# A change to a kernel

A Trainium2 kernel in raw Bass for eight cores. Each change is traced through the code before it is run; then its result is given, and at the end why.

## The inputs

The reference program's inputs, by name, type and shape, before any split over the cores:

~~~text
L0_attn_x: float32 [8, 2048, 1024]
L0_attn_time_decay: float32 [1024]
L0_attn_time_first: float32 [1024]
L0_attn_time_mix_k: float32 [1, 1, 1024]
L0_attn_time_mix_v: float32 [1, 1, 1024]
L0_attn_time_mix_r: float32 [1, 1, 1024]
L0_attn_W_k: float32 [1024, 1024]
L0_attn_W_v: float32 [1024, 1024]
L0_attn_W_r: float32 [1024, 1024]
L0_attn_W_o: float32 [1024, 1024]
L0_ffn_wqkv: float32 [2, 1024, 1536]
L0_ffn_q_scale: float32 [2, 64]
L0_ffn_k_scale: float32 [2, 64]
L0_ffn_wo: float32 [2, 512, 1024]
L0_ffn_ln_g: float32 [2, 1024]
L0_ffn_ln_b: float32 [2, 1024]
L0_ffn_w1: float32 [2, 1024, 5460]
L0_ffn_b1: float32 [2, 5460]
L0_ffn_w2: float32 [2, 2730, 1024]
L0_ffn_b2: float32 [2, 1024]
~~~

## The kernel

This version passes the check below. Parts that the changes do not touch are left out, as marked.

~~~python
import math
import numpy as np
from contextlib import ExitStack
import concourse.bass as bass
import concourse.mybir as mybir
from concourse.bass_utils import run_bass_kernel_spmd
F32 = mybir.dt.float32
BF16 = mybir.dt.bfloat16
AF = mybir.ActivationFunctionType
ALU = mybir.AluOpType
AX = mybir.AxisListType
T = 2048
# ... lines 13 to 24 left out
NT = T // 128
NPS = 4 * NF
NEG = -1.0e30
RING = 8
# ... lines 29 to 73 left out
        self.sem = sem
# ... lines 75 to 77 left out
    def tick(self, *name):
        self.n += 1
        if name:
            self.table[name] = self.n
        return 1
    def at(self, *name):
        return self.table.get(name, 1) if self.dry else self.table[name]
# ... lines 85 to 91 left out
def build(nc):
# ... lines 93 to 115 left out
    with es:
        sem = lambda nm: es.enter_context(nc.semaphore(nm))
        pe_done, dve_done, act_done, pool_done = (
            Done(sem("pe_done")), Done(sem("dve_done")),
            Done(sem("act_done")), Done(sem("pool_done")))
# ... lines 121 to 130 left out
        yt_in = [[sem(f"yt{l}{k}_in") for k in range(4)] for l in range(2)]
# ... lines 132 to 197 left out
        class Attn:
            def __init__(self, l):
# ... lines 200 to 205 left out
                self.KR = asb("KR", [128, 4, RING, 128], BF16)
                self.VR = asb("VR", [128, RING, 512], BF16)
# ... lines 208 to 211 left out
                self.QKB = asb("QKB", [128, 2, 1024], BF16)
                self.PRB = asb("PRB", [128, 2, 2, 640], BF16)
                self.PTB = asb("PTB", [128, 2, 2, 640], BF16)
                self.OTK = asb("OTK", [128, 2, 512], BF16)
                self.OF = asb("OF", [128, 2, 4, 128], BF16)
                self.YT = asb("YT", [128, 4, D], BF16)
                self.HQ = asb("HQ", [128, 2, CH, 128], BF16)
                self.RT = asb("RT", [128, 2, 4, 256], F32)
                self.QKS = asb("QKS", [128, 256], F32)
                self.SS = asb("SS", [128, 2, 16], F32)
                self.RN = asb("RN", [128, 4, 16], F32)
                self.MX = asb("MX", [128, 2, 2], F32)
                self.NB = asb("NB", [128, 2, 2], F32)
                self.SM = asb("SM", [128, 2, 8], F32)
                self.RC = asb("RC", [128, 2, 8], F32)
                self.YR = asb("YR", [128, 3, D], F32)
                self.PS = pa.enter_context(
                    nc.psum_tensor(f"psa_l{l}", [128, 4096], F32))
                pa.close()
            def bank(self, b):
                return self.PS[:, 512 * b:512 * b + 512]
            def slot(self, hp):
                return 1536 if hp == 3 else 0
            def score(self, hp):
                return self.PS[:, self.slot(hp):self.slot(hp) + 1280]
            def spare(self, hp):
                o = self.slot(hp) + 1280
                return self.PS[:, o:o + 256].bitcast(BF16)
            def qkv(self, n, i):
                return self.bank(i if n == 0 else 3 + i)
# ... lines 242 to 248 stand in the diff
                return self.bank(7)
        class Ffn:
            def __init__(self, l):
                pb = ExitStack()
                bsb = lambda nm, shp, dty: pb.enter_context(
                    nc.sbuf_tensor(nm + f"_l{l}", shp, dty))
                self.W1G = [None] * 6
                for g in (4, 5, 0, 1, 2, 3):
                    self.W1G[g] = bsb(f"W1G{g}", [128, CH, 1024 if g < 5 else 512], BF16)
                self.W2P = bsb("W2P", [128, NJ, 1024], BF16)
                self.HACT = bsb("HACT", [128, NJ, FT], BF16)
                self.HB = bsb("HB", [128, CH, FT], BF16)
                self.ZN = bsb("ZN", [128, 4, D], BF16)
                self.YL = bsb("YL", [128, 2, D], F32)
                self.YS = bsb("YS", [128, 3, D], F32)
                self.B2 = bsb("B2B", [128, D], F32)
                self.GE = bsb("GE", [128, 2, FT], BF16)
                self.X1 = bsb("X1T", [128, 2, D], BF16)
                self.BS = bsb("BS", [128, 4, 12], F32)
                self.MV = bsb("MV", [128, 4, 4], F32)
                ps = lambda nm, w, dty: pb.enter_context(
                    nc.psum_tensor(f"{nm}_l{l}", [128, w], dty))
                self.BA = [ps(f"ba{i}", 512, F32) for i in range(2)]
                self.BG = [ps(f"bg{i}", 512, F32) for i in range(2)]
                self.BY = [ps(f"by{i}", 512, F32) for i in range(2)]
                self.TP = [ps(f"tp{i}", 1024, BF16) for i in range(2)]
                pb.close()
        A, F = [], []
        for l in range(2):
            A.append(Attn(l))
# ... lines 279 to 295 left out
        for t_ in range(NT):
            ROT[rot_t(t_)] = ("ht", t_)
# ... lines 298 to 317 left out
        def out_pe(pe, g):
# ... lines 319 to 324 left out
            for half in range(2):
                for kc in range(CH):
                    i = pe.matmul(PO[:, 512 * half:512 * half + 512],
                                  WKVR[:, bb % 2, kc, tc * 128:tc * 128 + 128],
                                  WO[:, kc, 512 * half:512 * half + 512],
                                  start=(kc == 0), stop=(kc == CH - 1))
                i.then_inc(pe_done.sem, pe_done.tick("o", g, half))
# ... lines 332 to 346 left out
                    if p == 0:
                        pe.wait_ge(dve_done.sem, dve_done.at("mix", 1, b))
                    if b == 0 and p % 2 == 0:
                        pe.wait_ge(wv_in[p // 2], 16)
                    for j in range(2):
                        rot_free_pe(pe, rot_v(ps, j))
                        gemm_pe(pe, rot(rot_v(ps, j)), WV, XV, 2 * p + j, "v", ps, j)
                    if p == 0:
                        pe.wait_ge(dve_done.sem, dve_done.at("mix", 2, b))
                    if b == 0 and p % 2 == 0:
                        pe.wait_ge(wr_in[p // 2], 16)
                    for j in range(2):
                        rot_free_pe(pe, rot_r(ps, j))
                        gemm_pe(pe, rot(rot_r(ps, j)), WR, XR, 2 * p + j, "r", ps, j)
                    if ps + 5 < NT:
                        tr_pe(pe, ps + 5)
                if 0 <= ps - 5 < NT:
                    out_pe(pe, ps - 5)
        def window(n):
            ch = []
            for kk in range(5):
                c = n - 4 + kk
                if c < 0:
                    continue
                mask = "maskA" if kk == 0 else "maskB" if kk == 4 else None
                ch.append((c % RING, mask))
            return ch
# ... lines 374 to 390 stand in the diff
                elif n > 2:
                    pe.wait_ge(act_done.sem, act_done.at("ex", l, n - 3, 3, 1))
            for kc in range(CH):
                i = pe.matmul(R.qkv(n, w), R.HQ[:, n % 2, kc, :],
                              R.WQKV[:, kc, 512 * w:512 * w + 512],
                              start=(kc == 0), stop=(kc == CH - 1))
            i.then_inc(pe_done.sem, pe_done.tick("g" + "qkv"[w], l, n))
        def qk_tr(pe, dst, src):
            for c in range(4):
                i = pe.transpose(dst[:, c * 128:c * 128 + 128],
                                 src[:, c * 128:c * 128 + 128], cbf("ident"))
            return i
        def score_pe(pe, l, n, hp):
            R = A[l]
            S = R.score(hp)
            ch = window(n)
            if hp == 0:
                pe.wait_ge(act_done.sem, act_done.at("kr", l, n))
# ... lines 409 to 434 stand in the diff
            for h in range(2):
                i0 = 0
                while i0 < len(ch):
                    i1 = i0 + 1
                    while (i1 < len(ch) and ch[i1][0] == ch[i1 - 1][0] + 1
                           and (640 * h + 128 * i1) % 512):
                        i1 += 1
                    c0, c1 = 640 * h + 128 * i0, 640 * h + 128 * i1
                    masked = [m for m in range(i0, i1) if ch[m][1]]
                    i = pe.matmul(S[:, c0:c1], R.QZ[:, h, hp, n % 3, :],
                                  R.KR[:, hp, ch[i0][0]:ch[i0][0] + i1 - i0, :],
                                  start=True, stop=not masked)
                    for m in masked:
                        cm = 640 * h + 128 * m
                        i = pe.matmul(S[:, cm:cm + 128], cbf("ident"), cbf(ch[m][1]),
                                      start=False, stop=m == masked[-1])
                    i0 = i1
            i.then_inc(pe_done.sem, pe_done.tick("s", l, n, hp))
        def ptr_pe(pe, l, n, hp, h):
            R = A[l]
            nk = len(window(n))
            u = 4 * n + hp
            pe.wait_ge(act_done.sem, act_done.at("ex", l, n, hp, h))
            if h:
                pe.wait_ge(act_done.sem, act_done.at("pt", l, n, hp, 0))
            elif u:
                pe.wait_ge(dve_done.sem, dve_done.at("pt", l, (u - 1) // 4, (u - 1) % 4, 1))
                if hp == 1 and n:
                    pe.wait_ge(act_done.sem, act_done.at("of", l, n - 1))
            for kk in range(nk):
                i = pe.transpose(R.ptr()[:, kk * 128:kk * 128 + 128],
                                 R.PRB[:, u % 2, h, kk * 128:kk * 128 + 128],
                                 cbf("ident"))
            i.then_inc(pe_done.sem, pe_done.tick("tp", l, n, hp, h))
        def pv_pe(pe, l, n, hp):
            R = A[l]
            ch = window(n)
            if hp == 0:
# ... lines 473 to 479 stand in the diff
                else:
                    pe.wait_ge(dve_done.sem, dve_done.at("pt", l, n, hp, 1))
                hh = 2 * hp + h
                for kk in range(len(ch)):
                    i = pe.matmul(R.o()[:, hh * 64:hh * 64 + 64],
                                  R.PTB[:, hp % 2, h, kk * 128:kk * 128 + 128],
                                  R.VR[:, ch[kk][0], hh * 64:hh * 64 + 64],
                                  start=(kk == 0), stop=(kk == len(ch) - 1))
            i.then_inc(pe_done.sem, pe_done.tick("pv", l, n, hp))
        def ot_pe(pe, l, n):
            R = A[l]
            pe.wait_ge(dve_done.sem, dve_done.at("on", l, n))
            pe.wait_ge(dve_done.sem, dve_done.at("pt", l, n + 1, 0, 1) if n + 1 < NT
# ... lines 493 to 498 stand in the diff
                pe.wait_ge(act_done.sem, act_done.at("of", l, n))
                if n + 3 < NT:
                    pe.wait_ge(dve_done.sem, dve_done.at("t2", l, n + 3, 1))
                    pe.wait_ge(act_done.sem, act_done.at("sq", l, n + 3, 0))
                else:
                    pe.wait_ge(act_done.sem, act_done.at("ex", l, n if n + 1 == NT else n, 3, 1))
            for kc in range(4):
                i = pe.matmul(R.wo(half), R.OF[:, n % 2, kc, :],
                              R.WOF[:, kc, half * 512:half * 512 + 512],
                              start=(kc == 0), stop=(kc == 3))
            i.then_inc(pe_done.sem, pe_done.tick("wo", l, n, half))
        def attn_pe(pe, l):
            R = A[l]
            for n in range(3):
                hq_pe(pe, l, n)
            pe.wait_ge(wa_in[l], 32)
            for n in range(2):
                for w in range(3):
                    qkv_pe(pe, l, n, w)
            pe.wait_ge(pool_done.sem, pool_done.at("qb", l, 0))
            qk_tr(pe, R.ptr()[:, 0:512], R.QKB[:, 0, 0:512])
            pe.wait_ge(dve_done.sem, dve_done.at("kb", l, 0))
            qk_tr(pe, R.ptr()[:, 512:1024], R.QKB[:, 0, 512:1024]
                  ).then_inc(pe_done.sem, pe_done.tick("qkt", l, 0))
            score_pe(pe, l, 0, 0)
            for n in range(NT):
                ahead = n + 2 < NT
                if ahead:
                    qkv_pe(pe, l, n + 2, 0)
                if n:
                    pv_pe(pe, l, n - 1, 3)
                ptr_pe(pe, l, n, 0, 0)
                ptr_pe(pe, l, n, 0, 1)
                score_pe(pe, l, n, 1)
                if ahead:
                    qkv_pe(pe, l, n + 2, 1)
                if n:
                    ot_pe(pe, l, n - 1)
                if ahead:
                    qkv_pe(pe, l, n + 2, 2)
                pv_pe(pe, l, n, 0)
# ... lines 540 to 551 stand in the diff
                ptr_pe(pe, l, n, 2, 1)
                if n + 1 < NT:
                    score_pe(pe, l, n + 1, 0)
                ptr_pe(pe, l, n, 3, 0)
                pv_pe(pe, l, n, 2)
                ptr_pe(pe, l, n, 3, 1)
            pv_pe(pe, l, NT - 1, 3)
            ot_pe(pe, l, NT - 1)
            wo_pe(pe, l, NT - 1, 0)
            wo_pe(pe, l, NT - 1, 1)
        def zt_pe(pe, l, fb, p):
            R = F[l]
            pe.wait_ge(dve_done.sem, dve_done.at("zn", l, fb, 2 * p + 1))
            for half in range(2):
                if fb or p:
                    pe.wait_ge(dve_done.sem,
                               dve_done.at("hb", l, fb if p else fb - 1, 1 - p, half))
                for tt in range(2):
                    for cc in range(4):
                        c = half * 4 + cc
                        i = pe.transpose(
                            R.TP[half][:, cc * 256 + tt * 128:cc * 256 + tt * 128 + 128],
                            R.ZN[:, 2 * p + tt, c * 128:c * 128 + 128], cbf("ident"))
                i.then_inc(pe_done.sem, pe_done.tick("zt", l, fb, p, half))
        def ffn_pe(pe, l):
            R = F[l]
            zt_pe(pe, l, 0, 0)
            zt_pe(pe, l, 0, 1)
            for fb in range(NF):
                pe.wait_ge(dve_done.sem, dve_done.at("hb", l, fb, 1, 1))
                for j in range(NJ):
# ... lines 583 to 589 left out
                    for bank, s_ in ((R.BG[jp], 2 * j + 1), (R.BA[jp], 2 * j)):
                        for kc in range(CH):
                            i = pe.matmul(bank[:],
# ... lines 593 to 600 left out
                for tc in range(4):
                    for half in range(2):
                        first = tc == 0 and half == 0
# ... lines 604 to 607 left out
                        elif fb or tc:
                            pe.wait_ge(dve_done.sem,
                                       dve_done.at("ys", l, fb, tc - 1, half) if tc
                                       else dve_done.at("ys", l, fb - 1, 3, 1))
                        for j in range(NJ):
                            if first and j >= NJ - 2:
                                pe.wait_ge(dve_done.sem, dve_done.at("hact", l, fb, j))
                            i = pe.matmul(R.BY[half][:],
                                          R.HACT[:, j, tc * 128:tc * 128 + 128],
                                          R.W2P[:, j, half * 512:half * 512 + 512],
                                          start=(j == 0), stop=(j == NJ - 1))
                        i.then_inc(pe_done.sem, pe_done.tick("w2", l, fb, tc, half))
# ... lines 620 to 656 left out
        def dx_v(v, b):
            v.wait_ge(act_done.sem, act_done.at("ht", 4 * b + 3))
# ... lines 659 to 774 left out
                p = ps % 4
                g = ps - 6
                if ps < NPS:
                    decay_v(v, ps)
                if 0 <= g < NT:
                    ln2_v(v, g)
                if 1 <= ps <= NPS:
                    wkv_v(v, ps - 1)
                if ps + 6 < NT:
                    ln1_v(v, ps + 6)
                last = p == 3 and ps + 1 < NPS
                if last:
                    dx_v(v, ps // 4 + 1)
                if 0 <= g < NT and not last:
                    z_v(v, g)
                if ps < NPS:
                    state_v(v, ps)
                if last:
                    mix_v(v, 0, ps // 4 + 1)
                    if 0 <= g < NT:
                        z_v(v, g)
                    mix_v(v, 1, ps // 4 + 1)
                    mix_v(v, 2, ps // 4 + 1)
        def hq_v(v, l, n):
            R = A[l]
            v.wait_ge(pe_done.sem, pe_done.at("ht", l, n))
            if n >= 2:
# ... lines 802 to 808 stand in the diff
            qk = R.qkv(n, w).rearrange("p (h d) -> p h d", h=8)
            t1 = R.T1[:, p, 512 * w:512 * w + 512].rearrange("p (h d) -> p h d", h=8)
            t2 = R.T2[:, p, 512 * w:512 * w + 512].rearrange("p (h d) -> p h d", h=8)
            rt = R.RT[:, n // 4 % 2, n % 4, :].rearrange("p (s w d) -> p s w d", s=2, w=2)
            v.wait_ge(pe_done.sem, pe_done.at("g" + "qkv"[w], l, n))
            if w == 0:
                v.wait_ge(pool_done.sem, pool_done.at("rt", l, n // 4))
                if n >= 2:
                    v.wait_ge(pool_done.sem, pool_done.at("ka", l, n - 2))
                    v.wait_ge(dve_done.sem, dve_done.at("kb", l, n - 2))
            v.wait_ge(act_done.sem, act_done.at("sq", l, n, w))
            v.tensor_tensor(t1, qk, rt[:, 0, w].unsqueeze(1).to_broadcast([128, 8, 64]),
                            ALU.mult).then_inc(dve_done.sem, dve_done.tick())
            v.tensor_tensor(t2[:, :, 0:32], qk[:, :, 32:64],
                            rt[:, 1, w, 0:32].unsqueeze(1).to_broadcast([128, 8, 32]),
                            ALU.mult).then_inc(dve_done.sem, dve_done.tick())
            v.tensor_tensor(t2[:, :, 32:64], qk[:, :, 0:32],
                            rt[:, 1, w, 32:64].unsqueeze(1).to_broadcast([128, 8, 32]),
                            ALU.mult).then_inc(dve_done.sem, dve_done.tick("t2", l, n, w))
        def ss_v(v, l, n):
            R = A[l]
            v.wait_ge(act_done.sem, act_done.at("sq", l, n, 1))
            if n >= 2:
                v.wait_ge(act_done.sem, act_done.at("rn", l, n - 2))
            v.reduce_sum(R.SS[:, n % 2, :], R.SQ[:].rearrange("p (h d) -> p h d", h=16),
                         axis=AX.X).then_inc(dve_done.sem, dve_done.tick("sr", l, n))
            v.wait_ge(dve_done.sem, dve_done.at("sr", l, n))
            v.tensor_scalar_max(R.SS[:, n % 2, :], R.SS[:, n % 2, :], 1e-24
                                ).then_inc(dve_done.sem, dve_done.tick("ss", l, n))
        def kb_v(v, l, n):
            R = A[l]
# ... lines 840 to 847 stand in the diff
                            ALU.mult
                            ).then_inc(dve_done.sem, dve_done.tick("kb", l, n))
        def max_v(v, l, n, hp):
            R = A[l]
            u = 4 * n + hp
            nk = 128 * len(window(n))
            v.wait_ge(pe_done.sem, pe_done.at("s", l, n, hp))
            if u >= 2:
                v.wait_ge(act_done.sem, act_done.at("ex", l, (u - 2) // 4, (u - 2) % 4, 1))
                v.wait_ge(dve_done.sem, dve_done.at("nb", l, (u - 2) // 4, (u - 2) % 4))
            v.reduce_max(R.MX[:, u % 2, :],
                         R.score(hp).rearrange("p (h k) -> p h k", h=2)[:, :, 0:nk],
                         axis=AX.X, negate=True
                         ).then_inc(dve_done.sem, dve_done.tick("mx", l, n, hp))
            v.wait_ge(dve_done.sem, dve_done.at("mx", l, n, hp))
            v.tensor_tensor(R.NB[:, u % 2, :], R.MX[:, u % 2, :],
                            R.RN[:, n % 4, 2 * hp:2 * hp + 2], ALU.mult
                            ).then_inc(dve_done.sem, dve_done.tick("nb", l, n, hp))
        def pt_v(v, l, n, hp):
            R = A[l]
            nk = 128 * len(window(n))
            u = 4 * n + hp
            v.wait_ge(pe_done.sem, pe_done.at("tp", l, n, hp, 1))
            if u >= 2:
                v.wait_ge(pe_done.sem, pe_done.at("pv", l, (u - 2) // 4, (u - 2) % 4))
            v.tensor_copy(R.PTB[:, u % 2, 1, 0:nk], R.ptr()[:, 0:nk]
                          ).then_inc(dve_done.sem, dve_done.tick("pt", l, n, hp, 1))
        def on_v(v, l, n):
            R = A[l]
            v.wait_ge(act_done.sem, act_done.at("ex", l, n, 3, 1))
# ... lines 878 to 884 left out
                            R.o().rearrange("p (h d) -> p h d", h=8),
                            R.RC[:, n % 2, :].unsqueeze(2).to_broadcast([128, 8, 64]),
                            ALU.mult
                            ).then_inc(dve_done.sem, dve_done.tick("on", l, n))
        def ya_v(v, l, n, half):
            R = A[l]
            if half == 0:
                v.wait_ge(yr_in[l][n % 3], 16 * (n // 3 + 1))
            v.wait_ge(pe_done.sem, pe_done.at("wo", l, n, half))
            yr = R.YR[:, n % 3, half * 512:half * 512 + 512]
            v.tensor_tensor(yr, yr, R.wo(half), ALU.add
                            ).then_inc(dve_done.sem, dve_done.tick("ya", l, n, half))
        def attn_v(v, l):
            for n in range(3):
                hq_v(v, l, n)
                if n < 2:
                    rope_v(v, l, n, 0)
                    rope_v(v, l, n, 1)
                    ss_v(v, l, n)
            kb_v(v, l, 0)
            kb_v(v, l, 1)
            max_v(v, l, 0, 0)
            for n in range(NT):
                ahead = n + 2 < NT
                if n:
                    on_v(v, l, n - 1)
                pt_v(v, l, n, 0)
# ... lines 912 to 927 stand in the diff
                    ss_v(v, l, n + 2)
                if n + 1 < NT:
                    max_v(v, l, n + 1, 0)
                pt_v(v, l, n, 3)
                if ahead:
                    kb_v(v, l, n + 2)
            on_v(v, l, NT - 1)
            ya_v(v, l, NT - 1, 0)
            ya_v(v, l, NT - 1, 1)
        def lnstat_v(v, R, src, k, *name):
            for h in range(2):
                v.wait_ge(dve_done.sem, dve_done.n)
                v.bn_stats(R.BS[:, k, 6 * h:6 * h + 6], src[:, 512 * h:512 * h + 512]
                           ).then_inc(dve_done.sem, dve_done.tick())
            v.wait_ge(dve_done.sem, dve_done.n)
            v.bn_aggr(R.MV[:, k, 0:2], R.BS[:, k, :]
                      ).then_inc(dve_done.sem, dve_done.tick(*name))
        def zs_v(v, l, fb, p):
            R = F[l]
            for k in range(2):
                v.wait_ge(yl_in[l][k], 32 * (2 * fb + p + 1))
                lnstat_v(v, R, R.YL[:, k, :], k, "zv", l, fb, 2 * p + k)
        def zn_v(v, l, fb, p):
            R = F[l]
            v.wait_ge(act_done.sem, act_done.at("zr", l, fb, p))
            if fb:
                v.wait_ge(pe_done.sem, pe_done.at("zt", l, fb - 1, p, 1))
# ... lines 955 to 961 left out
        def hb_v(v, l, fb, p):
            R = F[l]
            for half in range(2):
                v.wait_ge(pe_done.sem, pe_done.at("zt", l, fb, p, half))
                for cc in range(4):
                    c = half * 4 + cc
                    v.wait_ge(dve_done.sem, dve_done.n)
                    v.tensor_scalar(R.HB[:, c, p * 256:p * 256 + 256],
                                    R.TP[half][:, cc * 256:cc * 256 + 256],
                                    smw(f"lng{l}")[:, c:c + 1],
                                    smw(f"lnb{l}")[:, c:c + 1], ALU.mult, ALU.add
                                    ).then_inc(dve_done.sem,
                                               dve_done.tick("hb", l, fb, p, half))
        def ffn_v(v, l):
# ... lines 976 to 981 left out
            for fb in range(NF):
# ... lines 983 to 996 left out
                for tc in range(4):
                    n = 4 * fb + tc
                    for half in range(2):
                        v.wait_ge(pe_done.sem, pe_done.at("w2", l, fb, tc, half))
                        v.wait_ge(pool_done.sem, pool_done.at("yb2", l, n))
                        v.wait_ge(dve_done.sem, dve_done.n)
                        ys = R.YS[:, n % 3, half * 512:half * 512 + 512]
                        v.tensor_tensor(ys, ys, R.BY[half][:], ALU.add
                                        ).then_inc(dve_done.sem,
                                                   dve_done.tick("ys", l, fb, tc, half))
# ... lines 1007 to 1034 left out
        def ht_s(s, t):
# ... lines 1036 to 1040 left out
            s.activation(H[:, b % 2, :, 2 + tc * 128:2 + tc * 128 + 128],
                         rot(rot_t(t)).bitcast(BF16).rearrange("p (c n) -> p c n", c=CH),
                         AF.Copy).then_inc(act_done.sem, act_done.tick("ht", t))
        def sc_s(s, m, b):
# ... lines 1045 to 1047 left out
            for c in range(CH):
                s.wait_ge(dve_done.sem, dve_done.at("dx", b, c // 4))
                s.activation(X[:, c, :], DX[:, c, :], AF.Copy, scale=TM[:, m, c:c + 1]
                             ).then_inc(act_done.sem, act_done.tick("sc", m, b))
        def vr_s(s, ps):
# ... lines 1053 to 1055 left out
            for j in range(2):
                s.wait_ge(pe_done.sem, pe_done.at("v", ps, j))
                s.activation(VT[:, k, j, :], rot(rot_v(ps, j)), AF.Copy
# ... lines 1059 to 1131 left out
                    y0_s(s, g)
                if ps < NPS:
                    rq_s(s, ps)
                if last:
                    if 0 <= g < NT:
                        y0_s(s, g)
                    sc_s(s, 1, ps // 4 + 1)
                    sc_s(s, 2, ps // 4 + 1)
        def sq_s(s, l, n, w):
            R = A[l]
            s.wait_ge(pe_done.sem, pe_done.at("g" + "qkv"[w], l, n))
            if n and w == 0:
                s.wait_ge(dve_done.sem, dve_done.at("sr", l, n - 1))
            s.activation(R.SQ[:, 512 * w:512 * w + 512], R.qkv(n, w), AF.Square
                         ).then_inc(act_done.sem, act_done.tick("sq", l, n, w))
        def vr_s2(s, l, n):
            R = A[l]
            s.wait_ge(pe_done.sem, pe_done.at("gv", l, n))
            s.activation(R.VR[:, n % RING, :], R.qkv(n, 2), AF.Copy
                         ).then_inc(act_done.sem, act_done.tick("vr", l, n))
        def rn_s(s, l, n):
            R = A[l]
            s.wait_ge(dve_done.sem, dve_done.at("ss", l, n))
            if n >= 4:
                s.wait_ge(dve_done.sem, dve_done.at("nb", l, n - 4, 3))
            s.activation(R.RN[:, n % 4, :], R.SS[:, n % 2, :], AF.Ln
                         ).then_inc(act_done.sem, act_done.tick("ln", l, n))
# ... lines 1159 to 1187 stand in the diff
            u = 4 * n + hp
            nk = 128 * len(window(n))
            S = R.score(hp)
            if h == 0:
                s.wait_ge(dve_done.sem, dve_done.at("nb", l, n, hp))
                if u >= 2:
# ... lines 1194 to 1199 stand in the diff
                         accum_out=R.SM[:, n % 2, 2 * hp + h:2 * hp + h + 1]
                         ).then_inc(act_done.sem, act_done.tick("ex", l, n, hp, h))
        def pt_s(s, l, n, hp):
            R = A[l]
            nk = 128 * len(window(n))
            u = 4 * n + hp
            s.wait_ge(pe_done.sem, pe_done.at("tp", l, n, hp, 0))
            if u >= 2:
                s.wait_ge(pe_done.sem, pe_done.at("pv", l, (u - 2) // 4, (u - 2) % 4))
            s.activation(R.PTB[:, u % 2, 0, 0:nk], R.ptr()[:, 0:nk], AF.Copy
                         ).then_inc(act_done.sem, act_done.tick("pt", l, n, hp, 0))
        def of_s(s, l, n):
            R = A[l]
            s.wait_ge(pe_done.sem, pe_done.at("ot", l, n))
            if n >= 2:
                s.wait_ge(pe_done.sem, pe_done.at("wo", l, n - 2, 1))
            s.activation(R.OF[:, n % 2, :, :],
                         R.ptr()[:, 0:512].rearrange("p (c n) -> p c n", c=4), AF.Copy
                         ).then_inc(act_done.sem, act_done.tick("of", l, n))
        def attn_s(s, l):
            for n in range(2):
                sq_s(s, l, n, 0)
                sq_s(s, l, n, 1)
                vr_s2(s, l, n)
                rn_s(s, l, n)
            qz_s(s, l, 0)
            kr_s(s, l, 0)
            for n in range(NT):
                ahead = n + 2 < NT
                ex_s(s, l, n, 0, 0)
                ex_s(s, l, n, 0, 1)
                pt_s(s, l, n, 0)
                if ahead:
                    sq_s(s, l, n + 2, 0)
                    sq_s(s, l, n + 2, 1)
                if n:
                    of_s(s, l, n - 1)
                ex_s(s, l, n, 1, 0)
# ... lines 1238 to 1250 stand in the diff
                if ahead:
                    rn_s(s, l, n + 2)
                pt_s(s, l, n, 3)
            of_s(s, l, NT - 1)
        def rstd_s(s, R, k, w, ready, *name):
            s.wait_ge(dve_done.sem, ready)
            s.wait_ge(act_done.sem, act_done.n)
            s.activation(R.MV[:, k:k + w, 2:3], R.MV[:, k:k + w, 1:2], AF.Ln,
                         bias=smw("eps")).then_inc(act_done.sem, act_done.tick())
            s.wait_ge(act_done.sem, act_done.n)
            s.activation(R.MV[:, k:k + w, 2:3], R.MV[:, k:k + w, 2:3], AF.Exp,
                         scale=-0.5).then_inc(act_done.sem, act_done.tick(*name))
        def ffn_s(s, l):
            R = F[l]
            for p in range(2):
                rstd_s(s, R, 0, 2, dve_done.at("zv", l, 0, 2 * p + 1), "zr", l, 0, p)
            for fb in range(NF):
                for j in range(NJ):
                    jp = j % 2
                    s.wait_ge(pe_done.sem, pe_done.at("w1g", l, fb, j))
                    if fb or j >= 2:
                        s.wait_ge(dve_done.sem,
                                  dve_done.at("hact", l, fb, j - 2) if j >= 2
                                  else dve_done.at("hact", l, fb - 1, NJ - 2 + j))
                    s.wait_ge(act_done.sem, act_done.n)
                    s.activation(R.GE[:, jp, :], R.BG[jp][:], AF.Gelu,
                                 bias=smw(f"b1i{l}")[:, 2 * j + 1:2 * j + 2]
# ... lines 1278 to 1320 left out
        def front_g(g):
            g.dma_start(out=CBF[:], in_=cstbf_h[:, 0:ncres]).then_inc(cbf_in, 16)
            for h in range(2):
                for W, src, done in ((WK, wkT_h, wk_in), (WV, wvT_h, wv_in),
                                     (WR, wrT_h, wr_in)):
                    g.dma_start(out=W[:, :, 512 * h:512 * h + 512],
                                in_=src.rearrange("(c p) o -> p c o", p=128)
# ... lines 1328 to 1339 left out
            for ps in range(NPS + 6):
# ... lines 1341 to 1345 left out
                if ps % 4 == 2 and ps + 2 < NPS:
                    b = ps // 4 + 1
                    g.wait_ge(act_done.sem, act_done.at("ht", 4 * b - 1))
                    if b >= 2:
                        g.wait_ge(dve_done.sem, dve_done.at("dx", b - 2, 1))
                    g.tensor_copy(H[:, b % 2, :, 1:2], H[:, 1 - b % 2, :, FT + 1:FT + 2]
                                  ).then_inc(pool_done.sem, pool_done.tick("hc", b))
                if ps + 6 < NT:
                    n1_g(g, ps + 6)
                if 0 <= q < NT:
                    negmean_g(g, MV3[:, q % 2, :], act_done.at("r3", q), "n3", q)
                if ps < NPS:
                    carry2_g(g, ps)
        def wait_stores(e, sems, n):
            for k in range(len(sems)):
                uses = (n - k + len(sems) - 1) // len(sems)
                if uses > 0:
                    e.wait_ge(sems[k], 16 * uses)
        def wof_g(g, l):
            g.dma_start(out=A[l].WOF[:], in_=wof_h[l].rearrange("(kc p) o -> p kc o", p=128)
                        ).then_inc(wa_in[l], 16)
        def wa_g(g, l):
            g.dma_start(out=A[l].WQKV[:], in_=wqkv_h[l].rearrange("(c p) o -> p c o", p=128)
                        ).then_inc(wa_in[l], 16)
            if l == 0:
                wof_g(g, 0)
        def yt_g(g, l, n):
# ... lines 1373 to 1379 stand in the diff
                        ).then_inc(yt_in[l][n % 4], 16)
        def rt_g(g, l, fb):
            R = A[l]
            g.wait_ge(rot_in[l][fb % 2], 16 * (fb // 2 + 1))
            if fb == 0:
                g.wait_ge(qks_in[l], 16)
            rt = R.RT[:, fb % 2, :, :]
            g.tensor_tensor(rt, rt, R.QKS[:].unsqueeze(1).to_broadcast([128, 4, 256]),
                            ALU.mult
                            ).then_inc(pool_done.sem, pool_done.tick("rt", l, fb))
        def qkb_g(g, l, n):
            R = A[l]
# ... lines 1392 to 1399 stand in the diff
            g.tensor_tensor(R.T1[:, p, 512:1024], R.T1[:, p, 512:1024],
                            R.T2[:, p, 512:1024], ALU.add
                            ).then_inc(pool_done.sem, pool_done.tick("ka", l, n))
        def attn_g(g, l):
            R = A[l]
            if l == 0:
                wait_stores(g, x1_out, NT)
                wait_stores(g, y0_out, NT)
                wa_g(g, 0)
                g.wait_ge(zero_out, 32)
            else:
                g.wait_ge(pe_done.sem, pe_done.at("w2", 0, NF - 1, 3, 1))
                wait_stores(g, yf_out[0], 4 * NF)
                wof_g(g, 1)
            for n in range(4):
                yt_g(g, l, n)
            for h in range(2):
                g.memset(R.QZ[64 - 64 * h:128 - 64 * h, h, :, :, :], 0.0
                         ).then_inc(pool_done.sem, pool_done.tick("qz", l, h))
                g.wait_ge(pool_done.sem, pool_done.at("qz", l, h))
            rt_g(g, l, 0)
            qkb_g(g, l, 0)
            qkb_g(g, l, 1)
            for n in range(4, 7):
                yt_g(g, l, n)
            for n in range(NT):
                if n % 4 == 1 and n + 4 < NT:
# ... lines 1427 to 1507 left out
        def yr_y(y, l, n):
            if n >= 3:
                y.wait_ge(ya_out[l][n % 3], 16 * (n // 3))
            y.dma_start(out=A[l].YR[:, n % 3, :],
                        in_=ya_h[1 + n * 128:1 + n * 128 + 128, :]
                        ).then_inc(yr_in[l][n % 3], 16)
        def rt_y(y, l, fb):
            if fb >= 2:
                y.wait_ge(dve_done.sem, dve_done.at("t2", l, 4 * fb - 5, 1))
            y.dma_start(out=A[l].RT[:, fb % 2, :, :],
# ... lines 1518 to 1520 left out
        def attn_y(y, l):
            R = A[l]
# ... lines 1523 to 1714 left out
~~~

## The check

Each version is built for the chip and then run in the instruction-level simulator with its race detector on. The run must end, and the outputs must be finite and agree with the reference within bounds. A version can fail by a data race, a semaphore race, a deadlock, NaN or inf, wrong values, a read of memory that it has not written, or a refusal by the build. The simulator fills memory that was never written with NaN and refuses most reads of bytes that still belong to an earlier tile. The race detector takes semaphore waits and drains, with what follows from them, as order. Queue order serves between TensorE's matmuls and transposes, except in the row-tile case below; on another engine it does not order a compute instruction's write after an earlier compute instruction's read, whatever the distance. It also counts as data races, when nothing orders them, two engines on one PSUM bank and 32-partition quadrant, reads included; two matmuls from different row tiles of one tiling mode into one bank and quadrant; and two Pool instructions in which different Q7 cores both read or both write the same 16 partitions, the cores being counted from each operand's start partition. A wait on an engine's compute instruction covers its earlier compute instructions. Most reads of SBUF or PSUM bytes last written under another tensor's name are refused, padding included.

## Change 1, to the kernel above

~~~diff
--- before.py
+++ after.py
@@ -242,7 +242,9 @@
             def wo(self, half):
                 return self.bank(3 + half)
             def hqt(self, n):
-                return self.bank((2, 5, 7)[n] if n < 3 else 5).bitcast(BF16)
+                return self.bank((2, 5, 7)[n]).bitcast(BF16)
+            def qkt(self):
+                return self.bank(5).bitcast(BF16)
             def ptr(self):
                 return self.bank(6).bitcast(BF16)
             def o(self):
@@ -374,17 +376,18 @@
         def hq_pe(pe, l, n):
             R = A[l]
             pe.wait_ge(yt_in[l][n % 4], 32 * (n // 4 + 1))
-            if n >= 3:
-                pe.wait_ge(act_done.sem, act_done.at("vr", l, n - 1))
-                pe.wait_ge(dve_done.sem, dve_done.at("hq", l, n - 1))
             for c in range(CH):
                 i = pe.transpose(R.hqt(n)[:, c * 128:c * 128 + 128],
                                  R.YT[:, n % 4, c * 128:c * 128 + 128], cbf("ident"))
             i.then_inc(pe_done.sem, pe_done.tick("ht", l, n))
+        def hq_half(pe, l, n, half):
+            R = A[l]
+            pe.wait_ge(yt_in[l][n % 4], 32 * (n // 4 + 1))
+            qk_tr(pe, R.spare(1 + half), R.YT[:, n % 4, 512 * half:512 * half + 512])
         def qkv_pe(pe, l, n, w):
             R = A[l]
             if w == 0:
-                pe.wait_ge(dve_done.sem, dve_done.at("hq", l, n))
+                pe.wait_ge(dve_done.sem, dve_done.at("hq", l, n, 1))
                 if n == 2:
                     pe.wait_ge(dve_done.sem, dve_done.at("t2", l, 1, 1))
                     pe.wait_ge(act_done.sem, act_done.at("sq", l, 1, 0))
@@ -409,26 +412,26 @@
                 pe.wait_ge(act_done.sem, act_done.at("qz", l, n))
                 if n:
                     pe.wait_ge(act_done.sem, act_done.at("ex", l, n - 1, 2, 1))
+                    if n + 2 < NT:
+                        pe.wait_ge(dve_done.sem, dve_done.at("hq", l, n + 2, 1))
                 else:
                     pe.wait_ge(dve_done.sem, dve_done.at("t2", l, 0, 1))
                     pe.wait_ge(act_done.sem, act_done.at("sq", l, 0, 0))
                     pe.wait_ge(pool_done.sem, pool_done.at("qz", l, 1))
             elif hp == 1:
                 pe.wait_ge(act_done.sem, act_done.at("ex", l, n, 0, 1))
-                if n + 1 < NT:
-                    pe.wait_ge(dve_done.sem, dve_done.at("kb", l, n + 1))
-                    qk_tr(pe, R.spare(1), R.QKB[:, (n + 1) % 2, 512:1024])
+                if n + 3 < NT:
+                    hq_half(pe, l, n + 3, 0)
             elif hp == 2:
                 pe.wait_ge(act_done.sem, act_done.at("ex", l, n, 1, 1))
-                if n + 1 < NT:
-                    pe.wait_ge(act_done.sem, act_done.at("kr", l, n + 1))
-                    pe.wait_ge(pool_done.sem, pool_done.at("qb", l, n + 1))
-                    qk_tr(pe, R.spare(2), R.QKB[:, (n + 1) % 2, 0:512])
+                if n + 3 < NT:
+                    pe.wait_ge(dve_done.sem, dve_done.at("hq", l, n + 3, 0))
+                    hq_half(pe, l, n + 3, 1)
             else:
                 if n:
                     pe.wait_ge(dve_done.sem, dve_done.at("ya", l, n - 1, 1))
-                if n + 3 < NT:
-                    pe.wait_ge(dve_done.sem, dve_done.at("hq", l, n + 3))
+                if n + 1 < NT:
+                    pe.wait_ge(act_done.sem, act_done.at("kr", l, n + 1))
                 if n == 0:
                     pe.wait_ge(dve_done.sem, dve_done.at("t2", l, 2, 1))
                     pe.wait_ge(act_done.sem, act_done.at("vr", l, 2))
@@ -473,7 +476,7 @@
                 if n:
                     pe.wait_ge(dve_done.sem, dve_done.at("on", l, n - 1))
                 else:
-                    pe.wait_ge(dve_done.sem, dve_done.at("hq", l, 2))
+                    pe.wait_ge(dve_done.sem, dve_done.at("hq", l, 2, 1))
             for h in range(2):
                 if h == 0:
                     pe.wait_ge(act_done.sem, act_done.at("pt", l, n, hp, 0))
@@ -493,6 +496,17 @@
                        else dve_done.at("pt", l, n, 3, 1))
             qk_tr(pe, R.ptr()[:, 0:512], R.OTK[:, n % 2, :]
                   ).then_inc(pe_done.sem, pe_done.tick("ot", l, n))
+        def qkt_pe(pe, l, n):
+            R = A[l]
+            if n + 1 < NT:
+                pe.wait_ge(act_done.sem, act_done.at("vr", l, n + 1))
+            else:
+                pe.wait_ge(act_done.sem, act_done.at("ex", l, n - 2, 3, 1))
+            pe.wait_ge(pool_done.sem, pool_done.at("qb", l, n))
+            qk_tr(pe, R.qkt()[:, 0:512], R.QKB[:, n % 2, 0:512])
+            pe.wait_ge(dve_done.sem, dve_done.at("kb", l, n))
+            qk_tr(pe, R.qkt()[:, 512:1024], R.QKB[:, n % 2, 512:1024]
+                  ).then_inc(pe_done.sem, pe_done.tick("qkt", l, n))
         def wo_pe(pe, l, n, half):
             R = A[l]
             if half == 0:
@@ -540,12 +554,12 @@
                 ptr_pe(pe, l, n, 1, 0)
                 if n:
                     wo_pe(pe, l, n - 1, 0)
+                if n + 1 < NT:
+                    qkt_pe(pe, l, n + 1)
                 score_pe(pe, l, n, 2)
                 ptr_pe(pe, l, n, 1, 1)
                 if n:
                     wo_pe(pe, l, n - 1, 1)
-                if n + 3 < NT:
-                    hq_pe(pe, l, n + 3)
                 score_pe(pe, l, n, 3)
                 ptr_pe(pe, l, n, 2, 0)
                 pv_pe(pe, l, n, 1)
@@ -802,7 +816,13 @@
                 v.wait_ge(pe_done.sem, pe_done.at("gv", l, n - 2))
             v.tensor_copy(R.HQ[:, n % 2, :, :],
                           R.hqt(n).rearrange("p (c n) -> p c n", c=8)
-                          ).then_inc(dve_done.sem, dve_done.tick("hq", l, n))
+                          ).then_inc(dve_done.sem, dve_done.tick("hq", l, n, 1))
+        def hqh_v(v, l, n, half):
+            R = A[l]
+            v.wait_ge(pe_done.sem, pe_done.at("s", l, n - 3, 1 + half))
+            v.tensor_copy(R.HQ[:, n % 2, 4 * half:4 * half + 4, :],
+                          R.spare(1 + half).rearrange("p (c n) -> p c n", c=4)
+                          ).then_inc(dve_done.sem, dve_done.tick("hq", l, n, half))
         def rope_v(v, l, n, w):
             R = A[l]
             p = n % 2
@@ -840,8 +860,7 @@
             v.wait_ge(pool_done.sem, pool_done.at("ka", l, n))
             v.wait_ge(act_done.sem, act_done.at("rn", l, n))
             if n >= 2:
-                v.wait_ge(pe_done.sem, pe_done.at("s", l, n - 3, 1) if n >= 3
-                          else pe_done.at("qkt", l, 0))
+                v.wait_ge(pe_done.sem, pe_done.at("qkt", l, n - 2))
             v.tensor_tensor(R.QKB[:, n % 2, 512:1024].rearrange("p (h d) -> p h d", h=8),
                             R.T1[:, n % 2, 512:1024].rearrange("p (h d) -> p h d", h=8),
                             R.RN[:, n % 4, 8:16].unsqueeze(2).to_broadcast([128, 8, 64]),
@@ -912,16 +931,18 @@
                 if ahead:
                     rope_v(v, l, n + 2, 0)
                 max_v(v, l, n, 1)
+                if n + 3 < NT:
+                    hqh_v(v, l, n + 3, 0)
                 if ahead:
                     rope_v(v, l, n + 2, 1)
                 if n:
                     ya_v(v, l, n - 1, 0)
                 max_v(v, l, n, 2)
+                if n + 3 < NT:
+                    hqh_v(v, l, n + 3, 1)
                 pt_v(v, l, n, 1)
                 if n:
                     ya_v(v, l, n - 1, 1)
-                if n + 3 < NT:
-                    hq_v(v, l, n + 3)
                 max_v(v, l, n, 3)
                 pt_v(v, l, n, 2)
                 if ahead:
@@ -1159,29 +1180,20 @@
             s.wait_ge(act_done.sem, act_done.at("ln", l, n))
             s.activation(R.RN[:, n % 4, :], R.RN[:, n % 4, :], AF.Exp, scale=-0.5
                          ).then_inc(act_done.sem, act_done.tick("rn", l, n))
+        def qk_src(l, n, o):
+            src = (A[l].qkt() if n else A[l].ptr())[:, o:o + 512]
+            return src.rearrange("p (c n) -> p c n", c=4)
         def qz_s(s, l, n):
             R = A[l]
-            if n:
-                s.wait_ge(dve_done.sem, dve_done.at("nb", l, n - 1, 2))
-                src = R.spare(2)
-            else:
-                s.wait_ge(pe_done.sem, pe_done.at("qkt", l, 0))
-                src = R.ptr()[:, 0:512]
-            src = src.rearrange("p (c n) -> p c n", c=4)
+            s.wait_ge(pe_done.sem, pe_done.at("qkt", l, n))
             for h in range(2):
                 s.activation(R.QZ[64 * h:64 * h + 64, h, :, n % 3, :],
-                             src[64 * h:64 * h + 64], AF.Copy
+                             qk_src(l, n, 0)[64 * h:64 * h + 64], AF.Copy
                              ).then_inc(act_done.sem, act_done.tick("qz", l, n))
         def kr_s(s, l, n):
             R = A[l]
-            if n:
-                s.wait_ge(dve_done.sem, dve_done.at("nb", l, n - 1, 1))
-                src = R.spare(1)
-            else:
-                s.wait_ge(pe_done.sem, pe_done.at("qkt", l, 0))
-                src = R.ptr()[:, 512:1024]
-            s.activation(R.KR[:, :, n % RING, :],
-                         src.rearrange("p (c n) -> p c n", c=4), AF.Copy
+            s.wait_ge(pe_done.sem, pe_done.at("qkt", l, n))
+            s.activation(R.KR[:, :, n % RING, :], qk_src(l, n, 512), AF.Copy
                          ).then_inc(act_done.sem, act_done.tick("kr", l, n))
         def ex_s(s, l, n, hp, h):
             R = A[l]
@@ -1194,6 +1206,8 @@
                     s.wait_ge(pe_done.sem, pe_done.at("tp", l, (u - 2) // 4, (u - 2) % 4, 1))
                 if n >= 2 and hp == 0:
                     s.wait_ge(dve_done.sem, dve_done.at("rc", l, n - 2))
+            if h and hp in (1, 2) and n + 3 < NT:
+                s.wait_ge(dve_done.sem, dve_done.at("hq", l, n + 3, hp - 1))
             s.activation(R.PRB[:, u % 2, h, 0:nk], S[:, 640 * h:640 * h + nk],
                          AF.Exp, bias=R.NB[:, u % 2, h:h + 1],
                          scale=R.RN[:, n % 4, 2 * hp + h:2 * hp + h + 1],
@@ -1238,13 +1252,12 @@
                 if ahead:
                     vr_s2(s, l, n + 2)
                 ex_s(s, l, n, 1, 1)
+                pt_s(s, l, n, 1)
                 if n + 1 < NT:
+                    qz_s(s, l, n + 1)
                     kr_s(s, l, n + 1)
-                pt_s(s, l, n, 1)
                 ex_s(s, l, n, 2, 0)
                 ex_s(s, l, n, 2, 1)
-                if n + 1 < NT:
-                    qz_s(s, l, n + 1)
                 pt_s(s, l, n, 2)
                 ex_s(s, l, n, 3, 0)
                 ex_s(s, l, n, 3, 1)
@@ -1373,7 +1386,8 @@
             R = A[l]
             r0 = n * 128
             if n >= 4:
-                g.wait_ge(pe_done.sem, pe_done.at("ht", l, n - 4))
+                g.wait_ge(pe_done.sem, pe_done.at("s", l, n - 7, 2) if n >= 7
+                          else pe_done.at("ht", l, n - 4))
             g.dma_start(out=R.YT[:, n % 4, 0:512], in_=ya_h[r0 + 1:r0 + 129, 0:512]
                         ).then_inc(yt_in[l][n % 4], 16)
             g.dma_start(out=R.YT[:, n % 4, 512:1024], in_=ya_h[r0:r0 + 128, 512:1024]
@@ -1392,8 +1406,7 @@
             p = n % 2
             g.wait_ge(dve_done.sem, dve_done.at("t2", l, n, 0))
             if n >= 2:
-                g.wait_ge(pe_done.sem, pe_done.at("s", l, n - 3, 2) if n >= 3
-                          else pe_done.at("qkt", l, 0))
+                g.wait_ge(pe_done.sem, pe_done.at("qkt", l, n - 2))
             g.tensor_tensor(R.QKB[:, p, 0:512], R.T1[:, p, 0:512], R.T2[:, p, 0:512],
                             ALU.add).then_inc(pool_done.sem, pool_done.tick("qb", l, n))
             g.wait_ge(dve_done.sem, dve_done.at("t2", l, n, 1))
~~~

### Trace

1. Hunks, in order.
- `hqt` keeps banks 2, 5, 7 for n<3; new `qkt()` is bank 5 as bf16.
- `hq_pe` loses its n>=3 waits; new `hq_half` transposes half of YT into `spare(1 + half)`, the upper half of bank 2; `qkv_pe` waits `hq,n,1`.
- `score_pe`: hp 0 gains a wait on hq(n+2,1); hp 1 and 2 carry `hq_half` instead of q/k transposes; hp 3 waits kr(n+1) instead of hq(n+3).
- `pv_pe` renames hq(2); new `qkt_pe` puts q and k in bank 5; the PE loop calls it before score(n,2) and drops `hq_pe`.
- DVE: `hq_v` tick renamed, `hqh_v` added, `kb_v` waits qkt(n-2), the loop places `hqh_v` after max(n,1) and max(n,2).
- ACT: `qz_s`/`kr_s` read bank 5 after qkt(n); `ex_s` h=1 waits on hq; both moved after pt(n,1).
- Pool: `yt_g` waits s(n-7,2); `qkb_g` waits qkt(n-2).

2. Bank map. `slot` gives hp 0..2 columns 0..1279: banks 0, 1 and the lower half of 2. Spare is 1280..1535, the upper half of bank 2, the same bytes for hp 1 and 2. hp 3 has 1536..2815: banks 3, 4 and the lower half of 5. `qkv(n,2)` for n>0 is bank 5, `wo` banks 3 and 4, `ptr` 6, `o` 7. All are views of PS, so no name changes. `qkt()` has 1024 bf16, exactly 2 KiB; `spare` has 512 bf16, matching the four 128-column transposes.

3. Bank 2 at a middle trip, n=5. Score(5,1) waits ex(5,0,1), which followed nb(5,0), so max and exp have finished with it. Then `hq_half(8,0)` writes the spare. Was the previous spare, hq(7,1), read? Score(5,0) waits `hq, l, n + 2, 1` = hq(7,1). Yes. The matmuls then write the lower half; PE queue order serves here, all with 128 rows.

4. Does anything else touch bank 2 while DVE runs `hqh_v(8,0)`? It waits s(5,1), which covers the earlier transposes. max(5,1) precedes it on DVE. ex(5,1,0) reads columns 0..639, banks 0 and 1. ex(5,1,1) reads 640..1279, so bank 2, and now waits hq(8,0) by `hp - 1` = 0. Score(5,2) waits ex(5,1,1) and hq(8,0) before `hq_half(8,1)`. ex(5,2,1) waits hq(8,1), and score(6,0) waits hq(8,1). No collision in the bank.

5. Do the score matmuls corrupt the transposed data, or the transposes the accumulation? The Trainium skill's PSUM page says `first_mm` clears bits and not data, and that a 2-byte transpose also clears the bank's bits. Clearing would harm an open group, but `hq_half` precedes the whole score group, and the mask matmuls follow their `start=True` matmul with no transpose in between. `qkt_pe` likewise lies between the finished v group and score 3. Pairs in the transposes are aligned, unit step, even count.

6. First trip, n=0. Bank 2 held qkv(0,2), read by `vr_s2(0)` before kr(0) on ACT; score(0,0) waits kr(0). hqt(0) was read before its gemm. `hq_half(3,0)` waits yt_in[3] at 32, the first fill. Edge: n+3<NT ends at n=12, NT=16. Score(13,0) still waits hq(15,1), since 15<16; score(14,0) has no half to wait for. ex uses the same n+3<NT bound.

7. HQ. `hqh_v(n+3, half)` writes slot (n+1)%2, last read by the gemms of n+1. The explicit gv wait is gone. Does s(n,1) cover it? `qkv_pe(n+1,2)` was issued in trip n-1, before score(n,1), so a PE wait on s(n,1) covers it. For n=0, gemm 1 is in the prologue. `qkv_pe(n+2,0)` waits hq(n+2,1), which follows half 0 on DVE.

8. YT. Slot n%4 holds token block n-4 before the refill. Block n-4 has its last transpose in score(n-7,2), and that is the waited tick for n>=7; blocks 0..2 use `ht`. n=7 reads s(0,2), after `hq_half(3,1)`. The loop's pool lines are partly left out; the prologue fills through 6, and the earlier `ht` tick came later in PE order than s(n-7,2), so the new wait is met sooner.

9. Bank 5, trip n=5: qkv(7,2), then qkt(6). Readers of the v result: only `vr_s2(7)`, since rope takes w 0 and 1. `qkt_pe(6)` waits vr(7). Score(4,3) there ended at ex(4,3,1), which `qkv_pe(7,0)` waits on as ex(n-3,3,1). Next writer: score(5,3) waits kr(6), and kr follows qz(6) on ACT, so both copies are finished. The next q/k, qkt(7), follows score(5,3) and another gemm.

10. Bank 5 at the ends. n=0: qkt(1) waits vr(2); hqt(1) was read before gemm 1. n=14: qkt(15) has 16<16 false, waits ex(13,3,1), the last occupant since no gemm 16 exists; max(13,3) preceded it. Score(14,3) waits kr(15). n=15: no qkt; score(15,3) overwrites score(14,3), but ptr(15,0,0) waited ex(15,0,0), later on ACT than ex(14,3,1). Closed.

11. qkt inputs. QKB[m%2] k half comes from kb(m), q half from qb(m), both waited. Refill m waits qkt(m-2), the last PE reader: kb(2) and qb(2) wait qkt(0), kb(3) waits qkt(1) from trip 0. That wait also orders DVE's own earlier write of the slot.

12. QZ and KR. qz(n+1) writes slot (n+1)%3, last read by score(n-2,3), which precedes qkt(n+1) on PE. The KR slot (n+1)%8 last held n-7, outside window n-4..n. Score(n+1,0) still waits kr and qz. For n=0 `qk_src` takes `ptr()`, columns 0 and 512, where the prologue put q and k; ptr(0,0,0) waits an exp that follows both copies. The partition slice [64, 4, 128] matches the QZ slice.

13. Is there a cycle in trip n? PE qkt(n+1) waits vr(n+2); ACT issues it after ex(n,1,0), which needs s(n,1), already issued. ACT's ex(n,1,1) waits hq(n+3,0), which DVE runs directly after max(n,1). pt(n,1) needs tp(n,1,0), before qkt on PE. qz(n+1) needs qkt(n+1), whose kb(n+1) dates from DVE trip n-1. Score(n,2) needs ex(n,1,1), before qz on ACT. DVE's `hqh_v(n+3,1)` needs the same s(n,2) as max(n,2). Score(n,3) needs kr(n+1) and ya(n-1,1), both reachable by then. wo(n-1,0) precedes qkt and needs t2(n+2,1), whose gemm precedes it. No cycle.

14. Names. Every shown reader of `hq` carries the half index; `hq_v` ticks `hq,n,1` for n<3, and pv uses hq(2,1). No shown reader of `ht` wants n>=3. The lines around the loads of the next phase are left out.

15. Legality: DVE and ACT each read one PSUM tensor and write SBUF; transposes are bf16 into bf16 views. No allocation grows.

16. Weighing: no fault is found. The riskiest access is `hqh_v` on bank 2 beside exp of the same score, closed by `if h and hp in (1, 2) and n + 3 < NT` in `ex_s` and by the hq waits in `score_pe`. Bank 5 is closed by vr before and kr after. The forecast is a pass, the remaining doubt lying in left-out lines.

Verdict before the run: it passes the check (chance of passing: 90 in 100).

### Result

The version passed the check. It also gave the right result on a Trainium2 chip.

## Why change 1 passed

A near version failed with a data race:

~~~text
PsumBankConflict: PSUM bank conflict (core 0): Activation READ(psa_l0) and the earlier DVE READ(psa_l0) both use PSUM bank 2, partitions 0-31, and nothing orders them: the earlier instruction is DVE instruction #609 and engine Activation is only synchronized with DVE instructions through #608.
Prior Instruction I-14005 : DVE TensorCopy out=[dt.bfloat16@HQ_l0_set:[[2048, 128], [1, 512]]] in=[dt.bfloat16@psa_l0_set+2560:[[8192, 128], [1, 512]]]  update:S[dve_done]++1
[cut]
~~~

From that version to this one:

~~~diff
--- before.py
+++ after.py
@@ -1207,4 +1207,6 @@
                 if n >= 2 and hp == 0:
                     s.wait_ge(dve_done.sem, dve_done.at("rc", l, n - 2))
+            if h and hp in (1, 2) and n + 3 < NT:
+                s.wait_ge(dve_done.sem, dve_done.at("hq", l, n + 3, hp - 1))
             s.activation(R.PRB[:, u % 2, h, 0:nk], S[:, 640 * h:640 * h + nk],
                          AF.Exp, bias=R.NB[:, u % 2, h:h + 1],
~~~

The riskiest spot is PSUM bank 2. Its upper half, `spare(1 + half)`, now holds the transposed YT half that `hqh_v` copies to HQ. The lower half holds the end of the same scores, which `ex_s` reads as `S[:, 640 * h:640 * h + nk]`. For h=1 at nk=640 that is columns 640 to 1279, so banks 1 and 2; h=0 stays in banks 0 and 1.

Both readers become ready from score(n, hp). `ex_s` waits `nb` only at h=0, and `hqh_v` comes after that `nb` on DVE, so the older waits do not cover the copy.

The line that does is `s.wait_ge(dve_done.sem, dve_done.at("hq", l, n + 3, hp - 1))`, under `if h and hp in (1, 2) and n + 3 < NT`.

The near version lacks exactly these two lines. Its message names the pair's earlier side: a DVE TensorCopy into HQ_l0 from psa_l0 at offset 2560, which is fp32 column 1280 counted in bf16. Activation was synchronized one DVE instruction short, through #608, with the copy being #609.

The deciding rule, from the check and the PSUM page: two engines on one bank and quadrant collide, reads included, even at disjoint columns.

The trace in hindsight. The forecast was right. Step 4 decided it: it found the exp of h=1 and the DVE copy on bank 2 and quoted the wait's index `hp - 1` = 0; step 16 named that pair as the riskiest. The clean run agrees with step 13 on a cycle and with steps 9 and 10 on bank 5, and it settles the doubt left by step 14 and step 16 about left-out lines. Step 8 rested partly on left-out Pool loop lines, as it said.

To carry over. When a change parks new data in the free part of a PSUM bank, check every engine that reads the rest of that bank, and look for a wait between each reader and the new copy, since an older wait may stop just before it.
